# A change to a kernel

A Trainium2 kernel in Tile for eight cores. Each change is traced through the code before it is run; then its result is given, and at the end why.

## The inputs

From the reference program:

~~~python
kernel_name = 'mk_xattn_ffn_d1_seqx_r8_a5a2f4'
~~~

The reference program's inputs, by name, type and shape, before any split over the cores:

~~~text
x: bfloat16 [4, 256, 256]
ctx_512: bfloat16 [4, 512, 64]
L0_xattn_Wq: bfloat16 [256, 256]
L0_xattn_Wkv_expand: bfloat16 [512, 64]
L0_xattn_Wout: bfloat16 [256, 256]
L0_ffn_gate_w: bfloat16 [16, 256]
L0_ffn_w_gate: bfloat16 [16, 256, 176]
L0_ffn_w_up: bfloat16 [16, 256, 176]
L0_ffn_w_down: bfloat16 [16, 176, 256]
L0_ffn_sw_gate: bfloat16 [256, 352]
L0_ffn_sw_up: bfloat16 [256, 352]
L0_ffn_sw_down: bfloat16 [352, 256]
~~~

## The kernel

This version passes the check below.

~~~python
from contextlib import ExitStack
import ml_dtypes
import numpy as np
import concourse.bass as bass
from concourse import mybir
F32 = mybir.dt.float32
BF = mybir.dt.bfloat16
ALU = mybir.AluOpType
ACT = mybir.ActivationFunctionType
BIG = 3.0e38
E = mybir.EngineType
def input_shard_spec():
    b = (("core_a", "core_b"), None, None)
    return {"x": b, "ctx_512": b}
def _consts():
    bf = ml_dtypes.bfloat16
    p = np.arange(128)
    bundle = np.zeros((128, 8 + 256), np.float32)
    bundle[:, 0:8] = p[:, None] // 16 == np.arange(8)[None, :]
    for eg in range(2):
        for e in range(16):
            bundle[e, 8 + eg * 128:8 + (eg + 1) * 128] = 8 * eg + p // 16 == e
    mask = np.zeros((128, 2, 64), np.float32)
    for h in range(2):
        mask[:, h, :] = p[:, None] <= 2 * np.arange(64)[None, :] + h
    amat = np.zeros((128, 8, 8, 128), np.float32)
    for c in range(8):
        b, h = c // 2, c % 2
        for r in range(8):
            rb, rh = r // 2, r % 2
            if rb < b:
                amat[:, c, r, :] = 1.0
            elif rb == b:
                amat[:, c, r, :] = 2 * p[:, None] + rh < 2 * p[None, :] + h
    return np.eye(128).astype(bf), bundle.astype(bf), mask.astype(bf), amat.reshape(128, 8, 1024).astype(bf)
def kernel(tc, ins, outs):
    nc = tc.nc
    x, ctx = ins["x"], ins["ctx_512"]
    wq, wkv, wo = ins["L0_xattn_Wq"], ins["L0_xattn_Wkv_expand"], ins["L0_xattn_Wout"]
    gw, wg, wu, wd = ins["L0_ffn_gate_w"], ins["L0_ffn_w_gate"], ins["L0_ffn_w_up"], ins["L0_ffn_w_down"]
    sg, su, sd = ins["L0_ffn_sw_gate"], ins["L0_ffn_sw_up"], ins["L0_ffn_sw_down"]
    out = outs[0]
    c_i, c_b, c_mask, c_a = _consts()
    d_i = nc.inline_tensor(c_i, name="cident")
    d_b = nc.inline_tensor(c_b, name="cbundle")
    d_mask = nc.inline_tensor(c_mask, name="cmask")
    d_a = nc.inline_tensor(c_a, name="camat")
    with ExitStack() as es:
        cp = es.enter_context(tc.sbuf_pool(name="cst", bufs=1))
        lp = es.enter_context(tc.sbuf_pool(name="loop", bufs=2))
        psT = es.enter_context(tc.psum_pool(name="psT", bufs=2))
        psB = es.enter_context(tc.psum_pool(name="psB", bufs=4))
        psO = es.enter_context(tc.psum_pool(name="psO", bufs=1))
        es.enter_context(tc.manual_schedule(engines={E.PE, E.Activation, E.DVE, E.Pool, E.SP}))
        def sb(shape, dt, name):
            return cp.tile(shape, dt, name=name)
        def tr_bank():
            return psT.tile([128, 1024], BF, name="tr")
        def big():
            return psB.tile([128, 512], F32, name="big")
        x2 = sb([128, 2, 256], BF, "x2")
        nc.sync.dma_start(out=x2[:], in_=x[0].rearrange("(i two) c -> i two c", two=2))
        ident = sb([128, 128], BF, "ident")
        nc.scalar.dma_start(out=ident[:], in_=d_i[:, :])
        wq_s = sb([128, 2, 256], BF, "wq_s")
        nc.sync.dma_start(out=wq_s[:], in_=wq.rearrange("(t p) c -> p t c", p=128))
        wkv_s = sb([128, 4, 64], BF, "wkv_s")
        nc.scalar.dma_start(out=wkv_s[:], in_=wkv.rearrange("(t p) c -> p t c", p=128))
        ctx_s = sb([128, 2, 64], BF, "ctx_s")
        nc.sync.dma_start(out=ctx_s[:], in_=ctx[0, 0:256, :].rearrange("(t p) c -> p t c", p=128))
        bun = sb([128, 264], BF, "bun")
        nc.sync.dma_start(out=bun[:], in_=d_b[:, :])
        hm = bun[:, 0:8]
        mask2 = sb([128, 2, 64], BF, "mask2")
        nc.sync.dma_start(out=mask2[:], in_=d_mask[:, :, :])
        gw_s = sb([16, 256], BF, "gw_s")
        nc.sync.dma_start(out=gw_s[:], in_=gw[:, :])
        wo_s = sb([128, 2, 256], BF, "wo_s")
        nc.sync.dma_start(out=wo_s[:], in_=wo.rearrange("(t p) c -> p t c", p=128))
        sg_s = sb([128, 2, 384], BF, "sg_s")
        su_s = sb([128, 2, 384], BF, "su_s")
        wgr = sb([128, 16, 352], BF, "wgr")
        wur = sb([128, 16, 352], BF, "wur")
        wg_s = sb([128, 2, 16, 176], BF, "wg_s")
        wu_s = sb([128, 2, 16, 176], BF, "wu_s")
        wd_s = sb([128, 25, 256], BF, "wd_s")
        eps = sb([128, 1], F32, "eps")
        nc.gpsimd.memset(eps[:], 1e-5)
        nc.scalar.preload_act_table_set("natural_log_exp_and_others")
        hsel = nc.vector.partition_id() % 2
        for t in (sg_s, su_s):
            nc.gpsimd.memset(t[:, :, 352:384], 0.0)
        nc.gpsimd.memset(wd_s[96:128, 24, :], 0.0)
        nc.sync.dma_start(out=sg_s[:, :, 0:352], in_=sg.rearrange("(p k) i -> p k i", k=2))
        nc.sync.dma_start(out=su_s[:, :, 0:352], in_=su.rearrange("(p k) i -> p k i", k=2))
        for g in range(2):
            for w_r, w in ((wgr, wg), (wur, wu)):
                nc.sync.dma_start(out=w_r[:, 8 * g:8 * g + 8, :], in_=w[8 * g:8 * g + 8].rearrange("e (p k) i -> p e (k i)", k=2))
        pid = nc.sync.partition_id()
        amat = sb([128, 8, 128], BF, "amat")
        nc.sync.dma_start(out=amat[:].rearrange("p a b -> p (a b)"), in_=d_a[:, bass.ds(pid, 1), :].rearrange("p o c -> p (o c)"))
        nc.sync.dma_start(out=wd_s[:, 22:24, :], in_=sd[0:256, :].rearrange("(j p) c -> p j c", p=128))
        nc.sync.dma_start(out=wd_s[0:96, 24, :], in_=sd[256:352, :])
        def load_wd(g):
            nc.sync.dma_start(
                out=wd_s[:, 11 * g:11 * g + 11, :],
                in_=wd[8 * g:8 * g + 8].rearrange("l (m j) c -> (l m) j c", m=16))
        load_wd(0)
        vaug = sb([128, 2, 16, 17], BF, "vaug")
        nc.gpsimd.memset(vaug[:, :, :, 16:17], 1.0)
        pt1 = [sb([128, 8, 128], BF, f"pt1_{i}") for i in range(2)]
        for i in range(2):
            nc.gpsimd.memset(pt1[i][:, :, 0:64], 0.0)
        wpad = sb([128, 128], BF, "wpad")
        nc.gpsimd.memset(wpad[:], 0.0)
        ones = sb([128, 128], BF, "ones")
        nc.gpsimd.memset(ones[:], 1.0)
        ls = sb([128, 20], F32, "ls")
        nc.gpsimd.memset(ls[:, 16:20], -BIG)
        t8 = sb([128, 8], F32, "t8")
        nc.gpsimd.memset(t8[:, 4:8], -BIG)
        def relayout(eng, w_s, w_r, e0, e1):
            o = w_s[:, :, e0:e1, :].rearrange("p k e i -> p e k i")
            i = w_r[:, e0:e1, :].rearrange("p e (k i) -> p e k i", k=2)
            (eng.copy if eng is nc.scalar else eng.tensor_copy)(o, i)
        for w_s, w_r in ((wg_s, wgr), (wu_s, wur)):
            for e0 in (0, 4):
                relayout(nc.gpsimd, w_s, w_r, e0, e0 + 4)
        relayout(nc.gpsimd, wg_s, wgr, 8, 12)
        def rstd(var, nm):
            lv = sb([128, 1], F32, nm + "lv")
            nc.scalar.activation(lv[:], var, ACT.Ln, bias=eps[:])
            rs = sb([128, 1], F32, nm + "rs")
            nc.scalar.activation(rs[:], lv[:], ACT.Exp, scale=-0.5)
            return rs
        xd = x2[:, bass.ds(hsel, 1), :].rearrange("p o c -> p (o c)")
        st1 = sb([128, 6], F32, "st1")
        nc.vector.bn_stats(st1[:], xd)
        xs = sb([128, 256], BF, "xs")
        nc.vector.tensor_copy(xs[:], xd)
        mv1 = sb([128, 2], F32, "mv1")
        nc.vector.bn_aggr(mv1[:], st1[:])
        rs1 = rstd(mv1[:, 1:2], "l1")
        xc = sb([128, 256], BF, "xc")
        nc.vector.tensor_scalar(xc[:], xs[:], mv1[:, 0:1], None, ALU.subtract)
        tq = tr_bank()
        for ot in range(2):
            for kt in range(2):
                nc.tensor.transpose(tq[:, kt * 256 + ot * 128:kt * 256 + ot * 128 + 128], wq_s[:, ot, kt * 128:(kt + 1) * 128], ident[:])
        tk = tr_bank()
        for i, src in enumerate((wkv_s[:, 0, :], wkv_s[:, 1, :], ctx_s[:, 0, :], ctx_s[:, 1, :], wkv_s[:, 2, :], wkv_s[:, 3, :])):
            nc.tensor.transpose(tk[0:64, i * 128:(i + 1) * 128], src, ident[:])
        wqT = sb([128, 2, 256], BF, "wqT")
        nc.scalar.copy(wqT[:].rearrange("p a b -> p (a b)"), tq[:, 0:512])
        dg1 = sb([128, 128], BF, "dg1")
        nc.vector.tensor_scalar(dg1[:], ident[:], rs1[:], None, ALU.mult)
        kvT = sb([64, 768], BF, "kvT")
        nc.vector.tensor_copy(kvT[:, 0:512], tk[0:64, 0:512])
        ctxT = kvT[:, 256:512]
        th = big()
        for kt in range(2):
            nc.tensor.matmul(th[:, kt * 128:(kt + 1) * 128], xc[:, kt * 128:(kt + 1) * 128], dg1[:], start=True, stop=True)
        kps = big()
        for t in range(2):
            nc.tensor.matmul(kps[:, t * 256:(t + 1) * 256], kvT[:, t * 128:(t + 1) * 128], ctxT, start=True, stop=True)
        hlT = sb([128, 2, 128], BF, "hlT")
        nc.vector.tensor_copy(hlT[:].rearrange("p a b -> p (a b)"), th[:, 0:256])
        kT = sb([128, 2, 256], BF, "kT")
        nc.scalar.copy(kT[:].rearrange("p a b -> p (a b)"), kps[:])
        qps = big()
        for ot in range(2):
            for kt in range(2):
                nc.tensor.matmul(qps[:, ot * 128:(ot + 1) * 128], wqT[:, kt, ot * 128:(ot + 1) * 128], hlT[:, kt, :], start=(kt == 0), stop=(kt == 1))
        mask = sb([128, 64], BF, "mask")
        nc.vector.tensor_copy(mask[:], mask2[:, bass.ds(hsel, 1), :].rearrange("p o c -> p (o c)"))
        qT = sb([128, 2, 128], BF, "qT")
        qx = sb([128, 2, 8, 128], BF, "qx")
        def expand(t, q4):
            nc.vector.tensor_tensor(
                qx[:, t, 4 * q4:4 * q4 + 4, :], qT[:, t, :].unsqueeze(1).broadcast_to([128, 4, 128]),
                hm[:, 4 * q4:4 * q4 + 4].unsqueeze(2).broadcast_to([128, 4, 128]), ALU.mult)
        nc.vector.tensor_copy(qT[:].rearrange("p a b -> p (a b)"), qps[:, 0:256])
        nc.scalar.copy(kvT[:, 512:768], tk[0:64, 512:768])
        oT = psO.tile([128, 16, 17], F32, name="oT")
        at = sb([128, 16, 16], BF, "at")
        atf = at[:].rearrange("p a b -> p (a b)")
        ri = sb([128, 16], F32, "ri")
        atT = sb([128, 2, 128], BF, "atT")
        woTB = sb([128, 2, 272], BF, "woTB")
        gT = sb([128, 2, 16], BF, "gT")
        xT = sb([128, 2, 128], BF, "xT")
        gsb = sb([128, 16], F32, "gsb")
        y = psO.tile([128, 272], F32, name="y")
        mb = mask[:].unsqueeze(1)
        pt0 = [sb([128, 8, 128], BF, f"pt0_{t}") for t in range(2)]
        ta = None
        def score(t, c):
            s = big()
            if c < 2:
                nc.tensor.matmul(s[:], kT[:, t, 0:128], qx[:, t, 4 * c:4 * c + 4, :].rearrange("p a b -> p (a b)"), start=True, stop=True)
                nc.scalar.activation(pt0[t][:, 4 * c:4 * c + 4, :].rearrange("p a b -> p (a b)"), s[:], ACT.Exp, scale=0.25)
            else:
                s3 = s[:].rearrange("p (a b) -> p a b", a=8)
                nc.tensor.matmul(s3, kT[:, t, 128:256], qx[:, t, :, 64:128], start=True, stop=True)
                nc.scalar.activation(pt1[t][:, :, 64:128], s3, ACT.Exp, scale=0.25)
        def causal(t, c):
            if c < 2:
                d = pt0[t][:, 4 * c:4 * c + 4, 0:64]
                nc.vector.tensor_tensor(d, d, mb.broadcast_to([128, 4, 64]), ALU.mult)
            else:
                d = pt1[t][:, :, 64:128]
                nc.vector.tensor_tensor(d, d, mb.broadcast_to([128, 8, 64]), ALU.mult)
        def pv(t):
            for j in range(8):
                h = 8 * t + j
                nc.tensor.matmul(oT[:, h, :], pt0[t][:, j, :], vaug[:, 0, h, :], start=True, stop=False)
                nc.tensor.matmul(oT[:, h, :], pt1[t][:, j, :], vaug[:, 1, h, :], start=False, stop=True)
        def norm(t):
            hs = slice(8 * t, 8 * t + 8)
            nc.vector.reciprocal(ri[:, hs], oT[:, hs, 16])
            nc.vector.tensor_tensor(at[:, hs, :], oT[:, hs, 0:16], ri[:, hs].unsqueeze(2).broadcast_to([128, 8, 16]), ALU.mult)
        expand(0, 0)
        score(0, 0)
        expand(0, 1)
        score(0, 1)
        vps = big()
        for t in range(2):
            nc.tensor.matmul(vps[:, t * 256:(t + 1) * 256], ctxT[:, t * 128:(t + 1) * 128], kvT[:, 512:768], start=True, stop=True)
        nc.vector.tensor_copy(vaug[:, :, :, 0:16], vps[:].rearrange("p (t h d) -> p t h d", t=2, h=16))
        expand(1, 0)
        score(0, 2)
        causal(0, 0)
        expand(1, 1)
        causal(0, 1)
        score(1, 0)
        tw = tr_bank()
        for ot in range(2):
            for kt in range(2):
                nc.tensor.transpose(tw[:, kt * 256 + ot * 128:kt * 256 + ot * 128 + 128], wo_s[:, ot, kt * 128:(kt + 1) * 128], ident[:])
        causal(0, 2)
        score(1, 1)
        tg = tr_bank()
        for kt in range(2):
            nc.tensor.transpose(tg[:, kt * 16:(kt + 1) * 16], gw_s[:, kt * 128:(kt + 1) * 128], ident[0:16, 0:16])
        for kt in range(2):
            nc.tensor.transpose(tg[:, 256 + kt * 128:256 + (kt + 1) * 128], xs[:, kt * 128:(kt + 1) * 128], ident[:])
        nc.vector.tensor_copy(gT[:].rearrange("p a b -> p (a b)"), tg[:, 0:32])
        score(1, 2)
        pv(0)
        causal(1, 0)
        norm(0)
        causal(1, 1)
        nc.scalar.copy(woTB[:, :, 0:256], tw[:, 0:512].rearrange("p (a b) -> p a b", a=2))
        nc.scalar.copy(xT[:].rearrange("p a b -> p (a b)"), tg[:, 256:512])
        bps = big()
        for ot in range(2):
            for ct in range(2):
                nc.tensor.matmul(bps[:, ot * 16:ot * 16 + 16], wo_s[:, ct, ot * 128:(ot + 1) * 128], gT[:, ct, :], start=(ct == 0), stop=(ct == 1))
        for ct in range(2):
            nc.tensor.matmul(bps[:, 32:48], ones[:], gT[:, ct, :], start=(ct == 0), stop=(ct == 1))
        ta = tr_bank()
        nc.tensor.transpose(ta[:, 0:128], atf[:, 0:128], ident[:])
        causal(1, 2)
        pv(1)
        nc.scalar.copy(woTB[:, :, 256:272], bps[:, 0:32].rearrange("p (a b) -> p a b", a=2))
        nc.scalar.copy(gsb[:], bps[:, 32:48])
        nc.scalar.copy(atT[:, 0, :], ta[:, 0:128])
        nc.tensor.matmul(y[:, 0:256], ident[:], xs[:], start=True, stop=False, skip_group_check=True)
        for kt in range(2):
            nc.tensor.matmul(y[:, 256:272], xT[:, kt, :], gT[:, kt, :], start=False, stop=False, skip_group_check=True)
        norm(1)
        nc.tensor.matmul(y[:], atT[:, 0, :], woTB[:, 0, :], start=False, stop=False, skip_group_check=True)
        nc.tensor.transpose(ta[:, 128:256], atf[:, 128:256], ident[:])
        nc.vector.tensor_copy(atT[:, 1, :], ta[:, 128:256])
        nc.tensor.matmul(y[:], atT[:, 1, :], woTB[:, 1, :], start=False, stop=True, skip_group_check=True)
        st2 = sb([128, 6], F32, "st2")
        nc.vector.bn_stats(st2[:], y[:, 0:256])
        mv2 = sb([128, 2], F32, "mv2")
        nc.vector.bn_aggr(mv2[:], st2[:])
        rs2 = rstd(mv2[:, 1:2], "l2")
        yb = sb([128, 256], BF, "yb")
        nc.vector.tensor_scalar(yb[:], y[:, 0:256], mv2[:, 0:1], None, ALU.subtract)
        nm = sb([128, 1], F32, "nm")
        nc.vector.tensor_scalar(nm[:], mv2[:, 0:1], -1.0, None, ALU.mult)
        dg2 = sb([128, 128], BF, "dg2")
        nc.vector.tensor_scalar(dg2[:], ident[:], rs2[:], None, ALU.mult)
        nc.vector.scalar_tensor_tensor(ls[:, 0:16], gsb[:], nm[:], y[:, 256:272], ALU.mult, ALU.add)
        hp = big()
        for kt in range(2):
            nc.tensor.matmul(hp[:, kt * 128:(kt + 1) * 128], yb[:, kt:kt + 255:2], dg2[:], start=True, stop=True)
        hT = sb([128, 2, 128], BF, "hT")
        m8 = sb([128, 8], F32, "m8")
        nc.vector.max(m8[:], ls[:, 0:16])
        nc.vector.tensor_copy(hT[:, 0, :], hp[:, 0:128])
        nc.scalar.copy(hT[:, 1, :], hp[:, 128:256])
        nc.vector.tensor_copy(t8[:, 0:4], m8[:, 0:4])
        nmx = sb([128, 1], F32, "nmx")
        nc.vector.tensor_scalar(nmx[:], m8[:, 0:1], rs2[:], -1.0, ALU.mult, ALU.mult)
        rp = sb([128, 20], F32, "rp")
        nc.vector.match_replace(rp[:], t8[:], ls[:], BIG)
        mk = sb([128, 16], BF, "mk")
        nc.vector.tensor_scalar(mk[:], rp[:, 0:16], BIG, None, ALU.is_ge)
        mall = sb([128, 8, 16], BF, "mall")
        with tc.collective(replica_groups=[list(range(8))], shared_outs=[mall[:]], sems=1) as cc:
            (recv,) = cc.sems
            inc = cc.remote_dma_broadcast_einops(mall[:], mk[:], remote_sem=recv, repeat="R p f -> S p R f")
            cc.wait_inc(recv, inc, acquire=[mall[:]])
        nc.vector.memset(wd_s[0:1, 11, 0:1], 0.0)
        load_wd(1)
        e16 = sb([128, 16], F32, "e16")
        z = sb([128, 1], F32, "z")
        nc.scalar.activation(e16[:], ls[:, 0:16], ACT.Exp, bias=nmx[:], scale=rs2[:], accum_out=z[:])
        nc.scalar.preload_act_table(ACT.Silu)
        em = sb([128, 16], F32, "em")
        s4 = sb([128, 1], F32, "s4")
        nc.vector.scalar_tensor_tensor(em[:], e16[:], 1.0, mk[:], ALU.mult, ALU.mult, accum_out=s4[:])
        for e0 in (8, 10):
            relayout(nc.vector, wu_s, wur, e0, e0 + 2)
        dn = sb([128, 1], F32, "dn")
        nc.vector.scalar_tensor_tensor(dn[:], z[:], 1e-20, s4[:], ALU.mult, ALU.add)
        for e0 in (12, 14):
            relayout(nc.vector, wu_s, wur, e0, e0 + 2)
        rd = sb([128, 1], F32, "rd")
        nc.vector.reciprocal(rd[:], dn[:])
        for e0 in (12, 14):
            relayout(nc.vector, wg_s, wgr, e0, e0 + 2)
        emr = sb([128, 16], F32, "emr")
        nc.vector.tensor_scalar(emr[:], em[:], rd[:], None, ALU.mult)
        groups = [[22, 23, 24]] + [[g * 11 + i for i in ib] for g in range(2) for ib in ((0, 1, 2, 3), (4, 5, 6, 7), (8, 9, 10))]
        wx = sb([128, 2, 128], BF, "wx")
        mids = {}
        def lhs(ws, ss, t, kt):
            if t >= 22:
                return ss[:, kt, (t - 22) * 128:(t - 21) * 128]
            g, i = t // 11, t % 11
            return ws[:, kt].rearrange("p e i -> p (e i)")[:, g * 1408 + i:g * 1408 + i + 1398:11]
        def gate_up(gi):
            ts = groups[gi]
            n = len(ts)
            ps = []
            for ws, ss in ((wg_s, sg_s), (wu_s, su_s)):
                dst = big()
                for k, t in enumerate(ts):
                    for kt in range(2):
                        nc.tensor.matmul(dst[:, k * 128:(k + 1) * 128], lhs(ws, ss, t, kt), hT[:, kt, :], start=(kt == 0), stop=(kt == 1))
                ps.append(dst)
            return ps
        def wxb(gi):
            n = len(groups[gi])
            return wx[:, groups[gi][0] // 11, :].unsqueeze(1).broadcast_to([128, n, 128])
        def silu(gi, ps):
            n = len(groups[gi])
            sl = lp.tile([128, 512], BF, name="sil")
            nc.scalar.activation(sl[:, 0:n * 128], ps[0][:, 0:n * 128], ACT.Silu)
            return sl
        def mid_first(gi, ps):
            n = len(groups[gi])
            sl = silu(gi, ps)
            m = sb([128, 4, 128], BF, f"mid{gi}")
            nc.vector.tensor_tensor(m[:, 0:n, :].rearrange("p a b -> p (a b)"), sl[:, 0:n * 128], ps[1][:, 0:n * 128], ALU.mult)
            mids[gi] = m
        def mid_weight(gi):
            n = len(groups[gi])
            m2 = sb([128, 4, 128], BF, f"midw{gi}")
            nc.vector.tensor_tensor(m2[:, 0:n, :], mids[gi][:, 0:n, :], wxb(gi), ALU.mult)
            mids[gi] = m2
        def mid_late(gi, ps):
            n = len(groups[gi])
            uw = sb([128, 4, 128], BF, f"uw{gi}")
            nc.vector.tensor_tensor(uw[:, 0:n, :], ps[1][:, 0:n * 128].rearrange("p (a b) -> p a b", a=n), wxb(gi), ALU.mult)
            sl = silu(gi, ps)
            m = sb([128, 4, 128], BF, f"mid{gi}")
            nc.vector.tensor_tensor(m[:, 0:n, :].rearrange("p a b -> p (a b)"), sl[:, 0:n * 128], uw[:, 0:n, :].rearrange("p a b -> p (a b)"), ALU.mult)
            mids[gi] = m
        def down(gi, last=False):
            ts = groups[gi]
            for k, t in enumerate(ts):
                nc.tensor.matmul(y[:, 0:256], mids[gi][:, k, :], wd_s[:, t, :], start=False, stop=(last and k == len(ts) - 1), skip_group_check=True)
        for gi in range(4):
            mid_first(gi, gate_up(gi))
        down(0)
        rk = psO.tile([128, 16, 17], F32, name="oT")
        rkf = rk[:, 0, 0:16]
        for r in range(8):
            nc.tensor.matmul(rkf, amat[:, r, :], mall[:, r, :], start=(r == 0), stop=(r == 7))
        nc.vector.scalar_tensor_tensor(wpad[:, 0:16], rkf, 127.5, emr[:], ALU.is_lt, ALU.mult)
        p4 = gate_up(4)
        tw2 = tr_bank()
        nc.tensor.transpose(tw2[:, 0:128], wpad[:], ident[:])
        wT = sb([128, 128], BF, "wT")
        nc.vector.tensor_copy(wT[:], tw2[:, 0:128])
        wxp = psO.tile([128, 16, 17], F32, name="oT")
        wxf = wxp[:].rearrange("p a b -> p (a b)")
        for eg in range(2):
            nc.tensor.matmul(wxf[:, eg * 128:(eg + 1) * 128], bun[:, 8 + eg * 128:8 + (eg + 1) * 128], wT[:], start=True, stop=True)
        nc.vector.tensor_copy(wx[:].rearrange("p a b -> p (a b)"), wxf[:, 0:256])
        mid_late(4, p4)
        p5 = gate_up(5)
        mid_weight(1)
        down(1)
        mid_weight(2)
        mid_late(5, p5)
        p6 = gate_up(6)
        down(2)
        mid_weight(3)
        mid_late(6, p6)
        down(3)
        down(4)
        down(5)
        down(6, last=True)
        yo = sb([128, 256], BF, "yo")
        nc.vector.tensor_copy(yo[:, 0:128], y[:, 0:128])
        nc.scalar.copy(yo[:, 128:256], y[:, 128:256])
        yall = sb([128, 8, 256], BF, "yall")
        with tc.collective(replica_groups=[list(range(8))], shared_outs=[yall[:]], sems=1) as cc:
            (recv,) = cc.sems
            inc = cc.remote_dma_broadcast_einops(yall[:], yo[:], remote_sem=recv, repeat="R p f -> S p R f")
            cc.wait_inc(recv, inc, acquire=[yall[:]])
        nc.sync.dma_start(out=out.rearrange("b (i h) c -> i b h c", h=2), in_=yall[:].rearrange("i (b h) c -> i b h c", h=2))
~~~

## The check

Each version is built for the chip and then run in the instruction-level simulator with its race detector on. The run must end, and the outputs must be finite and agree with the reference within bounds. A version can fail by a data race, a semaphore race, a deadlock, NaN or inf, wrong values, a read of memory that it has not written, or a refusal by the build. The simulator fills memory that was never written with NaN and refuses most reads of bytes that still belong to an earlier tile. Tile gives a tile its slot at its first write; tiles of one tag take their slots in the order in which the code first writes them, while other ready work may be reordered; a deadlock over slots is found when the kernel is built.

## Change 1, to the kernel above

~~~diff
--- before.py
+++ after.py
@@ -1,3 +1,4 @@
+import math
 from contextlib import ExitStack
 import ml_dtypes
 import numpy as np
@@ -23,6 +24,9 @@
     mask = np.zeros((128, 2, 64), np.float32)
     for h in range(2):
         mask[:, h, :] = p[:, None] <= 2 * np.arange(64)[None, :] + h
+    bias = np.zeros((128, 2, 256), np.float32)
+    for h in range(2):
+        bias[:, h, :] = np.where(np.arange(256)[None, :] <= 2 * p[:, None] + h, 0.0, -BIG)
     amat = np.zeros((128, 8, 8, 128), np.float32)
     for c in range(8):
         b, h = c // 2, c % 2
@@ -32,7 +36,7 @@
                 amat[:, c, r, :] = 1.0
             elif rb == b:
                 amat[:, c, r, :] = 2 * p[:, None] + rh < 2 * p[None, :] + h
-    return np.eye(128).astype(bf), bundle.astype(bf), mask.astype(bf), amat.reshape(128, 8, 1024).astype(bf)
+    return np.eye(128).astype(bf), bundle.astype(bf), mask.astype(bf), bias.astype(bf), amat.reshape(128, 8, 1024).astype(bf)
 def kernel(tc, ins, outs):
     nc = tc.nc
     x, ctx = ins["x"], ins["ctx_512"]
@@ -40,10 +44,11 @@
     gw, wg, wu, wd = ins["L0_ffn_gate_w"], ins["L0_ffn_w_gate"], ins["L0_ffn_w_up"], ins["L0_ffn_w_down"]
     sg, su, sd = ins["L0_ffn_sw_gate"], ins["L0_ffn_sw_up"], ins["L0_ffn_sw_down"]
     out = outs[0]
-    c_i, c_b, c_mask, c_a = _consts()
+    c_i, c_b, c_mask, c_bias, c_a = _consts()
     d_i = nc.inline_tensor(c_i, name="cident")
     d_b = nc.inline_tensor(c_b, name="cbundle")
     d_mask = nc.inline_tensor(c_mask, name="cmask")
+    d_bias = nc.inline_tensor(c_bias, name="cbias")
     d_a = nc.inline_tensor(c_a, name="camat")
     with ExitStack() as es:
         cp = es.enter_context(tc.sbuf_pool(name="cst", bufs=1))
@@ -81,8 +86,8 @@
         su_s = sb([128, 2, 384], BF, "su_s")
         wgr = sb([128, 16, 352], BF, "wgr")
         wur = sb([128, 16, 352], BF, "wur")
-        wg_s = sb([128, 2, 16, 176], BF, "wg_s")
-        wu_s = sb([128, 2, 16, 176], BF, "wu_s")
+        wg_s = [sb([128, 2, 8, 176], BF, f"wg_s{g}") for g in range(2)]
+        wu_s = [sb([128, 2, 8, 176], BF, f"wu_s{g}") for g in range(2)]
         wd_s = sb([128, 25, 256], BF, "wd_s")
         eps = sb([128, 1], F32, "eps")
         nc.gpsimd.memset(eps[:], 1e-5)
@@ -106,6 +111,8 @@
                 out=wd_s[:, 11 * g:11 * g + 11, :],
                 in_=wd[8 * g:8 * g + 8].rearrange("l (m j) c -> (l m) j c", m=16))
         load_wd(0)
+        bias = sb([128, 256], BF, "bias")
+        nc.sync.dma_start(out=bias[:], in_=d_bias[:, bass.ds(pid % 2, 1), :].rearrange("p o c -> p (o c)"))
         vaug = sb([128, 2, 16, 17], BF, "vaug")
         nc.gpsimd.memset(vaug[:, :, :, 16:17], 1.0)
         pt1 = [sb([128, 8, 128], BF, f"pt1_{i}") for i in range(2)]
@@ -119,14 +126,19 @@
         nc.gpsimd.memset(ls[:, 16:20], -BIG)
         t8 = sb([128, 8], F32, "t8")
         nc.gpsimd.memset(t8[:, 4:8], -BIG)
-        def relayout(eng, w_s, w_r, e0, e1):
-            o = w_s[:, :, e0:e1, :].rearrange("p k e i -> p e k i")
-            i = w_r[:, e0:e1, :].rearrange("p e (k i) -> p e k i", k=2)
-            (eng.copy if eng is nc.scalar else eng.tensor_copy)(o, i)
+        hmx = sb([128, 8, 128], BF, "hmx")
+        nc.gpsimd.tensor_copy(hmx[:], hm.unsqueeze(2).broadcast_to([128, 8, 128]))
+        ebase = sb([128, 16], F32, "ebase")
+        nc.gpsimd.memset(ebase[:], math.e)
+        def relayout(eng, w_s, w_r, g, e0, e1):
+            eng.tensor_copy(
+                w_s[g][:, :, e0:e1, :].rearrange("p k e i -> p e k i"),
+                w_r[:, 8 * g + e0:8 * g + e1, :].rearrange("p e (k i) -> p e k i", k=2))
         for w_s, w_r in ((wg_s, wgr), (wu_s, wur)):
             for e0 in (0, 4):
-                relayout(nc.gpsimd, w_s, w_r, e0, e0 + 4)
-        relayout(nc.gpsimd, wg_s, wgr, 8, 12)
+                relayout(nc.gpsimd, w_s, w_r, 0, e0, e0 + 4)
+        for e0 in (0, 2, 4, 6):
+            relayout(nc.gpsimd, wg_s, wgr, 1, e0, e0 + 2)
         def rstd(var, nm):
             lv = sb([128, 1], F32, nm + "lv")
             nc.scalar.activation(lv[:], var, ACT.Ln, bias=eps[:])
@@ -148,39 +160,55 @@
             for kt in range(2):
                 nc.tensor.transpose(tq[:, kt * 256 + ot * 128:kt * 256 + ot * 128 + 128], wq_s[:, ot, kt * 128:(kt + 1) * 128], ident[:])
         tk = tr_bank()
-        for i, src in enumerate((wkv_s[:, 0, :], wkv_s[:, 1, :], ctx_s[:, 0, :], ctx_s[:, 1, :], wkv_s[:, 2, :], wkv_s[:, 3, :])):
+        def kv_tr(i, src):
             nc.tensor.transpose(tk[0:64, i * 128:(i + 1) * 128], src, ident[:])
+        kv_tr(0, wkv_s[:, 0, :])
+        kv_tr(1, wkv_s[:, 1, :])
         wqT = sb([128, 2, 256], BF, "wqT")
         nc.scalar.copy(wqT[:].rearrange("p a b -> p (a b)"), tq[:, 0:512])
         dg1 = sb([128, 128], BF, "dg1")
         nc.vector.tensor_scalar(dg1[:], ident[:], rs1[:], None, ALU.mult)
-        kvT = sb([64, 768], BF, "kvT")
-        nc.vector.tensor_copy(kvT[:, 0:512], tk[0:64, 0:512])
+        th = [big() for _ in range(2)]
+        for kt in range(2):
+            nc.tensor.matmul(th[kt][:, 0:128], xc[:, kt * 128:(kt + 1) * 128], dg1[:], start=True, stop=True)
+        kv_tr(2, ctx_s[:, 0, :])
+        kv_tr(3, ctx_s[:, 1, :])
+        hlT = [sb([128, 128], BF, f"hlT{kt}") for kt in range(2)]
+        nc.vector.tensor_copy(hlT[0][:], th[0][:, 0:128])
+        nc.scalar.copy(hlT[1][:], th[1][:, 0:128])
+        kvT = sb([64, 512], BF, "kvT")
+        nc.vector.tensor_copy(kvT[:], tk[0:64, 0:512])
         ctxT = kvT[:, 256:512]
-        th = big()
-        for kt in range(2):
-            nc.tensor.matmul(th[:, kt * 128:(kt + 1) * 128], xc[:, kt * 128:(kt + 1) * 128], dg1[:], start=True, stop=True)
-        kps = big()
+        tv = tr_bank()
+        for i in range(2):
+            nc.tensor.transpose(tv[0:64, i * 128:(i + 1) * 128], wkv_s[:, 2 + i, :], ident[:])
+        wvT = sb([64, 256], BF, "wvT")
+        nc.scalar.copy(wvT[:], tv[0:64, 0:256])
+        qps = [big() for _ in range(2)]
+        qT = [sb([128, 128], BF, f"qT{t}") for t in range(2)]
+        kT = [sb([128, 256], BF, f"kT{t}") for t in range(2)]
+        kps = [None, None]
+        def q_mm(t):
+            for kt in range(2):
+                nc.tensor.matmul(qps[t][:, 0:128], wqT[:, kt, t * 128:(t + 1) * 128], hlT[kt][:], start=(kt == 0), stop=(kt == 1))
+        def k_mm(t):
+            kps[t] = big()
+            nc.tensor.matmul(kps[t][:, 0:256], kvT[:, t * 128:(t + 1) * 128], ctxT, start=True, stop=True)
+        q_mm(0)
+        k_mm(0)
+        nc.vector.tensor_copy(qT[0][:], qps[0][:, 0:128])
+        nc.scalar.copy(kT[0][:], kps[0][:, 0:256])
+        q_mm(1)
+        k_mm(1)
+        vps = big()
         for t in range(2):
-            nc.tensor.matmul(kps[:, t * 256:(t + 1) * 256], kvT[:, t * 128:(t + 1) * 128], ctxT, start=True, stop=True)
-        hlT = sb([128, 2, 128], BF, "hlT")
-        nc.vector.tensor_copy(hlT[:].rearrange("p a b -> p (a b)"), th[:, 0:256])
-        kT = sb([128, 2, 256], BF, "kT")
-        nc.scalar.copy(kT[:].rearrange("p a b -> p (a b)"), kps[:])
-        qps = big()
-        for ot in range(2):
-            for kt in range(2):
-                nc.tensor.matmul(qps[:, ot * 128:(ot + 1) * 128], wqT[:, kt, ot * 128:(ot + 1) * 128], hlT[:, kt, :], start=(kt == 0), stop=(kt == 1))
+            nc.tensor.matmul(vps[:, t * 256:(t + 1) * 256], ctxT[:, t * 128:(t + 1) * 128], wvT[:], start=True, stop=True)
         mask = sb([128, 64], BF, "mask")
-        nc.vector.tensor_copy(mask[:], mask2[:, bass.ds(hsel, 1), :].rearrange("p o c -> p (o c)"))
-        qT = sb([128, 2, 128], BF, "qT")
         qx = sb([128, 2, 8, 128], BF, "qx")
         def expand(t, q4):
             nc.vector.tensor_tensor(
-                qx[:, t, 4 * q4:4 * q4 + 4, :], qT[:, t, :].unsqueeze(1).broadcast_to([128, 4, 128]),
-                hm[:, 4 * q4:4 * q4 + 4].unsqueeze(2).broadcast_to([128, 4, 128]), ALU.mult)
-        nc.vector.tensor_copy(qT[:].rearrange("p a b -> p (a b)"), qps[:, 0:256])
-        nc.scalar.copy(kvT[:, 512:768], tk[0:64, 512:768])
+                qx[:, t, 4 * q4:4 * q4 + 4, :], qT[t][:].unsqueeze(1).broadcast_to([128, 4, 128]),
+                hmx[:, 4 * q4:4 * q4 + 4, :], ALU.mult)
         oT = psO.tile([128, 16, 17], F32, name="oT")
         at = sb([128, 16, 16], BF, "at")
         atf = at[:].rearrange("p a b -> p (a b)")
@@ -197,11 +225,11 @@
         def score(t, c):
             s = big()
             if c < 2:
-                nc.tensor.matmul(s[:], kT[:, t, 0:128], qx[:, t, 4 * c:4 * c + 4, :].rearrange("p a b -> p (a b)"), start=True, stop=True)
+                nc.tensor.matmul(s[:], kT[t][:, 0:128], qx[:, t, 4 * c:4 * c + 4, :].rearrange("p a b -> p (a b)"), start=True, stop=True)
                 nc.scalar.activation(pt0[t][:, 4 * c:4 * c + 4, :].rearrange("p a b -> p (a b)"), s[:], ACT.Exp, scale=0.25)
             else:
                 s3 = s[:].rearrange("p (a b) -> p a b", a=8)
-                nc.tensor.matmul(s3, kT[:, t, 128:256], qx[:, t, :, 64:128], start=True, stop=True)
+                nc.tensor.matmul(s3, kT[t][:, 128:256], qx[:, t, :, 64:128], start=True, stop=True)
                 nc.scalar.activation(pt1[t][:, :, 64:128], s3, ACT.Exp, scale=0.25)
         def causal(t, c):
             if c < 2:
@@ -210,11 +238,10 @@
             else:
                 d = pt1[t][:, :, 64:128]
                 nc.vector.tensor_tensor(d, d, mb.broadcast_to([128, 8, 64]), ALU.mult)
-        def pv(t):
+        def pv(t, kb):
             for j in range(8):
                 h = 8 * t + j
-                nc.tensor.matmul(oT[:, h, :], pt0[t][:, j, :], vaug[:, 0, h, :], start=True, stop=False)
-                nc.tensor.matmul(oT[:, h, :], pt1[t][:, j, :], vaug[:, 1, h, :], start=False, stop=True)
+                nc.tensor.matmul(oT[:, h, :], (pt0, pt1)[kb][t][:, j, :], vaug[:, kb, h, :], start=(kb == 0 and t == 0 and j == 0), stop=(kb == 1), skip_group_check=True)
         def norm(t):
             hs = slice(8 * t, 8 * t + 8)
             nc.vector.reciprocal(ri[:, hs], oT[:, hs, 16])
@@ -223,31 +250,33 @@
         score(0, 0)
         expand(0, 1)
         score(0, 1)
-        vps = big()
-        for t in range(2):
-            nc.tensor.matmul(vps[:, t * 256:(t + 1) * 256], ctxT[:, t * 128:(t + 1) * 128], kvT[:, 512:768], start=True, stop=True)
-        nc.vector.tensor_copy(vaug[:, :, :, 0:16], vps[:].rearrange("p (t h d) -> p t h d", t=2, h=16))
+        nc.vector.tensor_copy(qT[1][:], qps[1][:, 0:128])
+        nc.vector.tensor_copy(mask[:], mask2[:, bass.ds(hsel, 1), :].rearrange("p o c -> p (o c)"))
+        nc.scalar.copy(kT[1][:], kps[1][:, 0:256])
+        score(0, 2)
         expand(1, 0)
-        score(0, 2)
         causal(0, 0)
         expand(1, 1)
         causal(0, 1)
         score(1, 0)
+        nc.scalar.copy(vaug[:, :, :, 0:16], vps[:].rearrange("p (t h d) -> p t h d", t=2, h=16))
+        causal(0, 2)
+        score(1, 1)
         tw = tr_bank()
         for ot in range(2):
             for kt in range(2):
                 nc.tensor.transpose(tw[:, kt * 256 + ot * 128:kt * 256 + ot * 128 + 128], wo_s[:, ot, kt * 128:(kt + 1) * 128], ident[:])
-        causal(0, 2)
-        score(1, 1)
+        causal(1, 0)
+        score(1, 2)
         tg = tr_bank()
         for kt in range(2):
             nc.tensor.transpose(tg[:, kt * 16:(kt + 1) * 16], gw_s[:, kt * 128:(kt + 1) * 128], ident[0:16, 0:16])
         for kt in range(2):
             nc.tensor.transpose(tg[:, 256 + kt * 128:256 + (kt + 1) * 128], xs[:, kt * 128:(kt + 1) * 128], ident[:])
+        pv(0, 0)
+        pv(0, 1)
+        nc.tensor.matmul(y[:, 0:256], ident[:], xs[:], start=True, stop=False, skip_group_check=True)
         nc.vector.tensor_copy(gT[:].rearrange("p a b -> p (a b)"), tg[:, 0:32])
-        score(1, 2)
-        pv(0)
-        causal(1, 0)
         norm(0)
         causal(1, 1)
         nc.scalar.copy(woTB[:, :, 0:256], tw[:, 0:512].rearrange("p (a b) -> p a b", a=2))
@@ -258,48 +287,100 @@
                 nc.tensor.matmul(bps[:, ot * 16:ot * 16 + 16], wo_s[:, ct, ot * 128:(ot + 1) * 128], gT[:, ct, :], start=(ct == 0), stop=(ct == 1))
         for ct in range(2):
             nc.tensor.matmul(bps[:, 32:48], ones[:], gT[:, ct, :], start=(ct == 0), stop=(ct == 1))
+        pv(1, 0)
         ta = tr_bank()
         nc.tensor.transpose(ta[:, 0:128], atf[:, 0:128], ident[:])
-        causal(1, 2)
-        pv(1)
         nc.scalar.copy(woTB[:, :, 256:272], bps[:, 0:32].rearrange("p (a b) -> p a b", a=2))
         nc.scalar.copy(gsb[:], bps[:, 32:48])
         nc.scalar.copy(atT[:, 0, :], ta[:, 0:128])
-        nc.tensor.matmul(y[:, 0:256], ident[:], xs[:], start=True, stop=False, skip_group_check=True)
-        for kt in range(2):
-            nc.tensor.matmul(y[:, 256:272], xT[:, kt, :], gT[:, kt, :], start=False, stop=False, skip_group_check=True)
+        causal(1, 2)
+        pv(1, 1)
         norm(1)
-        nc.tensor.matmul(y[:], atT[:, 0, :], woTB[:, 0, :], start=False, stop=False, skip_group_check=True)
-        nc.tensor.transpose(ta[:, 128:256], atf[:, 128:256], ident[:])
-        nc.vector.tensor_copy(atT[:, 1, :], ta[:, 128:256])
-        nc.tensor.matmul(y[:], atT[:, 1, :], woTB[:, 1, :], start=False, stop=True, skip_group_check=True)
-        st2 = sb([128, 6], F32, "st2")
-        nc.vector.bn_stats(st2[:], y[:, 0:256])
-        mv2 = sb([128, 2], F32, "mv2")
-        nc.vector.bn_aggr(mv2[:], st2[:])
-        rs2 = rstd(mv2[:, 1:2], "l2")
-        yb = sb([128, 256], BF, "yb")
-        nc.vector.tensor_scalar(yb[:], y[:, 0:256], mv2[:, 0:1], None, ALU.subtract)
-        nm = sb([128, 1], F32, "nm")
-        nc.vector.tensor_scalar(nm[:], mv2[:, 0:1], -1.0, None, ALU.mult)
-        dg2 = sb([128, 128], BF, "dg2")
-        nc.vector.tensor_scalar(dg2[:], ident[:], rs2[:], None, ALU.mult)
-        nc.vector.scalar_tensor_tensor(ls[:, 0:16], gsb[:], nm[:], y[:, 256:272], ALU.mult, ALU.add)
-        hp = big()
-        for kt in range(2):
-            nc.tensor.matmul(hp[:, kt * 128:(kt + 1) * 128], yb[:, kt:kt + 255:2], dg2[:], start=True, stop=True)
+        def start_y():
+            for kt in range(2):
+                nc.tensor.matmul(y[:, 256:272], xT[:, kt, :], gT[:, kt, :], start=False, stop=False, skip_group_check=True)
+            nc.tensor.matmul(y[:], atT[:, 0, :], woTB[:, 0, :], start=False, stop=False, skip_group_check=True)
+        flag = sb([1, 1], mybir.dt.int32, "flag")
+        ok = sb([128, 16], BF, "ok")
+        cnt = sb([128, 1], F32, "cnt")
+        cntb = sb([128, 1], BF, "cntb")
+        def check_sums():
+            nc.vector.tensor_scalar(ok[:], oT[:, :, 16], 1e-20, None, ALU.is_ge)
+            nc.vector.scalar_tensor_tensor(ok[:], oT[:, :, 16], 1e30, ok[:], ALU.is_le, ALU.mult, accum_out=cnt[:])
+            nc.vector.tensor_copy(cntb[:], cnt[:])
+        def check_flag():
+            fp = big()
+            nc.tensor.matmul(fp[0:1, 0:1], cntb[:], ones[:, 0:1], start=True, stop=True)
+            nc.vector.tensor_scalar(flag[:], fp[0:1, 0:1], 2047.5, None, ALU.is_lt)
         hT = sb([128, 2, 128], BF, "hT")
         m8 = sb([128, 8], F32, "m8")
-        nc.vector.max(m8[:], ls[:, 0:16])
-        nc.vector.tensor_copy(hT[:, 0, :], hp[:, 0:128])
-        nc.scalar.copy(hT[:, 1, :], hp[:, 128:256])
-        nc.vector.tensor_copy(t8[:, 0:4], m8[:, 0:4])
-        nmx = sb([128, 1], F32, "nmx")
-        nc.vector.tensor_scalar(nmx[:], m8[:, 0:1], rs2[:], -1.0, ALU.mult, ALU.mult)
+        aexp = sb([128, 16], F32, "aexp")
         rp = sb([128, 20], F32, "rp")
-        nc.vector.match_replace(rp[:], t8[:], ls[:], BIG)
         mk = sb([128, 16], BF, "mk")
-        nc.vector.tensor_scalar(mk[:], rp[:, 0:16], BIG, None, ALU.is_ge)
+        st2 = sb([128, 6], F32, "st2")
+        mv2 = sb([128, 2], F32, "mv2")
+        lv2 = sb([128, 1], F32, "lv2")
+        rs2 = sb([128, 1], F32, "rs2")
+        yb = sb([128, 256], BF, "yb")
+        nm = sb([128, 1], F32, "nm")
+        dg2 = sb([128, 128], BF, "dg2")
+        def finish_y(mid=None):
+            nc.tensor.transpose(ta[:, 128:256], atf[:, 128:256], ident[:])
+            nc.vector.tensor_copy(atT[:, 1, :], ta[:, 128:256])
+            nc.tensor.matmul(y[:], atT[:, 1, :], woTB[:, 1, :], start=False, stop=True, skip_group_check=True)
+            if mid is not None:
+                mid()
+            nc.vector.bn_stats(st2[:], y[:, 0:256])
+            nc.vector.bn_aggr(mv2[:], st2[:])
+            nc.scalar.activation(lv2[:], mv2[:, 1:2], ACT.Ln, bias=eps[:])
+            nc.scalar.activation(rs2[:], lv2[:], ACT.Exp, scale=-0.5)
+            nc.scalar.preload_act_table(ACT.Silu)
+            nc.vector.tensor_scalar(yb[:], y[:, 0:256], mv2[:, 0:1], None, ALU.subtract)
+            nc.vector.tensor_scalar(nm[:], mv2[:, 0:1], -1.0, None, ALU.mult)
+            nc.vector.tensor_scalar(dg2[:], ident[:], rs2[:], None, ALU.mult)
+            nc.vector.scalar_tensor_tensor(ls[:, 0:16], gsb[:], nm[:], y[:, 256:272], ALU.mult, ALU.add)
+            hp = big()
+            for kt in range(2):
+                nc.tensor.matmul(hp[:, kt * 128:(kt + 1) * 128], yb[:, kt:kt + 255:2], dg2[:], start=True, stop=True)
+            nc.vector.max(m8[:], ls[:, 0:16])
+            nc.vector.tensor_copy(hT[:].rearrange("p a b -> p (a b)"), hp[:, 0:256])
+            nc.vector.tensor_copy(t8[:, 0:4], m8[:, 0:4])
+            nc.vector.tensor_scalar(aexp[:], ls[:, 0:16], m8[:, 0:1], rs2[:], ALU.subtract, ALU.mult)
+            nc.vector.match_replace(rp[:], t8[:], ls[:], BIG)
+            nc.vector.tensor_scalar(mk[:], rp[:, 0:16], BIG, None, ALU.is_ge)
+        def exact_attention():
+            for h in range(16):
+                t, j = h // 8, h % 8
+                s = big()
+                nc.tensor.matmul(s[:, 0:256], ident[:], bias[:], start=True, stop=False)
+                nc.tensor.matmul(s[:, 0:256], qx[:, t, j, :], kT[t][:], start=False, stop=True)
+                mx = lp.tile([128, 1], F32, name="mx")
+                nc.vector.reduce_max(mx[:], s[:, 0:256], axis=mybir.AxisListType.X)
+                nx = lp.tile([128, 1], F32, name="nx")
+                nc.vector.tensor_scalar(nx[:], mx[:], -0.25, None, ALU.mult)
+                pr = lp.tile([128, 256], BF, name="pr")
+                nc.scalar.activation(pr[:], s[:, 0:256], ACT.Exp, bias=nx[:], scale=0.25)
+                tp = tr_bank()
+                for kb in range(2):
+                    nc.tensor.transpose(tp[:, kb * 128:(kb + 1) * 128], pr[:, kb * 128:(kb + 1) * 128], ident[:])
+                pT = lp.tile([128, 256], BF, name="pT")
+                nc.vector.tensor_copy(pT[:], tp[:, 0:256])
+                for kb in range(2):
+                    nc.tensor.matmul(oT[:, h, :], pT[:, kb * 128:(kb + 1) * 128], vaug[:, kb, h, :], start=(kb == 0 and h == 0), stop=(kb == 1), skip_group_check=True)
+        start_y()
+        check_sums()
+        finish_y(check_flag)
+        unsafe = nc.values_load(flag[0:1, 0:1], engines=[E.PE, E.Activation, E.DVE], min_val=0, max_val=1)
+        with tc.If(unsafe > 0):
+            exact_attention()
+            norm(0)
+            norm(1)
+            ta = tr_bank()
+            nc.tensor.transpose(ta[:, 0:128], atf[:, 0:128], ident[:])
+            nc.vector.tensor_copy(atT[:, 0, :], ta[:, 0:128])
+            nc.tensor.matmul(y[:, 0:256], ident[:], xs[:], start=True, stop=False, skip_group_check=True)
+            start_y()
+            finish_y()
         mall = sb([128, 8, 16], BF, "mall")
         with tc.collective(replica_groups=[list(range(8))], shared_outs=[mall[:]], sems=1) as cc:
             (recv,) = cc.sems
@@ -308,24 +389,22 @@
         nc.vector.memset(wd_s[0:1, 11, 0:1], 0.0)
         load_wd(1)
         e16 = sb([128, 16], F32, "e16")
+        nc.gpsimd.tensor_tensor(e16[:], ebase[:], aexp[:], ALU.pow)
+        for e0 in (0, 2, 4, 6):
+            relayout(nc.gpsimd, wu_s, wur, 1, e0, e0 + 2)
         z = sb([128, 1], F32, "z")
-        nc.scalar.activation(e16[:], ls[:, 0:16], ACT.Exp, bias=nmx[:], scale=rs2[:], accum_out=z[:])
-        nc.scalar.preload_act_table(ACT.Silu)
+        ez = sb([128, 16], F32, "ez")
         em = sb([128, 16], F32, "em")
         s4 = sb([128, 1], F32, "s4")
-        nc.vector.scalar_tensor_tensor(em[:], e16[:], 1.0, mk[:], ALU.mult, ALU.mult, accum_out=s4[:])
-        for e0 in (8, 10):
-            relayout(nc.vector, wu_s, wur, e0, e0 + 2)
         dn = sb([128, 1], F32, "dn")
-        nc.vector.scalar_tensor_tensor(dn[:], z[:], 1e-20, s4[:], ALU.mult, ALU.add)
-        for e0 in (12, 14):
-            relayout(nc.vector, wu_s, wur, e0, e0 + 2)
         rd = sb([128, 1], F32, "rd")
-        nc.vector.reciprocal(rd[:], dn[:])
-        for e0 in (12, 14):
-            relayout(nc.vector, wg_s, wgr, e0, e0 + 2)
         emr = sb([128, 16], F32, "emr")
-        nc.vector.tensor_scalar(emr[:], em[:], rd[:], None, ALU.mult)
+        def weights():
+            nc.vector.scalar_tensor_tensor(em[:], e16[:], 1.0, mk[:], ALU.mult, ALU.mult, accum_out=s4[:])
+            nc.vector.scalar_tensor_tensor(ez[:], e16[:], 1e-20, e16[:], ALU.mult, ALU.min, accum_out=z[:])
+            nc.vector.tensor_tensor(dn[:], z[:], s4[:], ALU.add)
+            nc.vector.reciprocal(rd[:], dn[:])
+            nc.vector.tensor_scalar(emr[:], em[:], rd[:], None, ALU.mult)
         groups = [[22, 23, 24]] + [[g * 11 + i for i in ib] for g in range(2) for ib in ((0, 1, 2, 3), (4, 5, 6, 7), (8, 9, 10))]
         wx = sb([128, 2, 128], BF, "wx")
         mids = {}
@@ -333,7 +412,7 @@
             if t >= 22:
                 return ss[:, kt, (t - 22) * 128:(t - 21) * 128]
             g, i = t // 11, t % 11
-            return ws[:, kt].rearrange("p e i -> p (e i)")[:, g * 1408 + i:g * 1408 + i + 1398:11]
+            return ws[g][:, kt].rearrange("p e i -> p (e i)")[:, i:i + 1398:11]
         def gate_up(gi):
             ts = groups[gi]
             n = len(ts)
@@ -376,7 +455,9 @@
             ts = groups[gi]
             for k, t in enumerate(ts):
                 nc.tensor.matmul(y[:, 0:256], mids[gi][:, k, :], wd_s[:, t, :], start=False, stop=(last and k == len(ts) - 1), skip_group_check=True)
-        for gi in range(4):
+        mid_first(0, gate_up(0))
+        weights()
+        for gi in range(1, 4):
             mid_first(gi, gate_up(gi))
         down(0)
         rk = psO.tile([128, 16, 17], F32, name="oT")
@@ -409,8 +490,7 @@
         down(5)
         down(6, last=True)
         yo = sb([128, 256], BF, "yo")
-        nc.vector.tensor_copy(yo[:, 0:128], y[:, 0:128])
-        nc.scalar.copy(yo[:, 128:256], y[:, 128:256])
+        nc.scalar.copy(yo[:], y[:, 0:256])
         yall = sb([128, 8, 256], BF, "yall")
         with tc.collective(replica_groups=[list(range(8))], shared_outs=[yall[:]], sems=1) as cc:
             (recv,) = cc.sems
~~~

### Trace

1. Hunks in order.
- `_consts`: adds `bias` [128,2,256] and `d_bias`.
- `wg_s`, `wu_s`: each becomes two tiles [128,2,8,176].
- New SBUF: `bias` loaded at `pid % 2`, `hmx`, `ebase`. `relayout` takes `g`; more of it runs on Pool.
- Projections: `th`, `qps`, `kps`, `hlT`, `qT`, `kT` split per half, `tv`/`wvT` replace part of `tk`/`kvT`. Tags `big` (4 banks) and `tr` (2 banks).
- `pv(t, kb)` with one `start`; reordered attention; `y` opened earlier.
- `check_sums`, `check_flag`, `values_load`, a `tc.If` with `exact_attention`, and `finish_y`.
- Softmax of the gate by Pool `pow`; `weights()` after `mid_first(0)`.
- `lhs` indexes `ws[g]`; `yo` is one ScalarE copy.

2. Tag `big`. First writes in code order: th0, th1, qps0, kps0 fill four slots. qps1 needs th0, read by `tensor_copy(hlT[0][:], ...)`, printed earlier. kps1 needs th1, read by the ScalarE copy, earlier. vps takes qps0's slot after `qT[0]` is copied; s(0,0) takes kps0's after `kT[0]`. Is s(0,1) stuck, since qps1, kps1 and vps are still unread in code order? s(0,0) is read by its Exp before s(0,1) is written, so one slot frees. Even if PE waited for qps1 instead, the DVE copy of `qT[1]` follows `expand(0, 1)`, which needs no later PE work. From score(0,2) on, qps1 and kps1 are freed as well. bps, fp and hp each follow released tiles. No cycle.

3. Tag `tr`: tq, tk, tv, tw, tg, ta. tv needs tq's slot, read by the `wqT` copy. tw needs tk's, read by the `kvT` copy. tg needs tv's, read by `wvT`. ta needs tw's, read by the `woTB[:, :, 0:256]` copy printed before ta. In the If, tp alternates over slots whose readers precede. `finish_y` names `ta` from the enclosing function, so the second call uses the tile made in the If. Banks: 2 + 4 + 2 (`oT`, `y`, 1088 bytes each) = 8.

4. Written bits in `oT`. `start=(kb == 0 and t == 0 and j == 0)`: would head 8 add to stale data? The Trainium skill's PSUM page says that a first matmul clears the bits of the whole bank over its quadrants, and later matmuls overwrite where a bit is clear. pv(0,0) h=0 clears all 272 columns' bits; h=1..7 overwrite; pv(0,1) adds; pv(1,0) finds columns 136..271 clear and overwrites; pv(1,1) adds. M is 128, so all quadrants are covered. In the exact path, h=0 clears again; h=1, kb=0 overwrites and kb=1 adds. Sound.

5. Bits in `y`. `y[:, 0:256]` starts and clears the bank; `y[:, 256:272]` overwrites at kt=0 and adds at kt=1; both `atT` products add. `down` later adds to set bits. The If repeats the start, so either path leaves a full sum.

6. Operands ahead of `pv`. pv(0,0) needs causal(0,0) and (0,1), both printed before, and `vaug`, copied on ScalarE after score(1,0). pv(0,1) needs causal(0,2), before it. pv(1,0) needs causal(1,0) and (1,1), before it. pv(1,1) follows causal(1,2). `mask` is now copied after `qT[1]`; the first causal is later on the same DVE queue. The ones column of `vaug` and zero halves of `pt1` come from Pool memsets as before.

7. PE against DVE. PE runs pv(0,*), the `y` start, bps, pv(1,0), ta. bps waits for `gT`, which on DVE follows causal(1,0) alone. norm(0) waits for pv(0,1), already ahead on PE. pv(1,0) waits for causal(1,1) after norm(0). No cycle.

8. Split tiles. `kvT` holds 512 columns: Wk at 0..255, `ctxT` at 256..511, filled from tk columns 0..511 by four transposes. `wvT` takes tv 0..255. vps is [128,256] per t. `lhs`: `i:i + 1398:11` gives 128 columns, ending at 10 + 127*11 = 1407 of 1408. `relayout` for g=1 covers `wg_s[1]` and `wu_s[1]` experts 0..7 in pairs; for g=0 in fours. Every byte read by gate_up is written.

9. Pool. Queue: memsets, `hmx` (waits for `bun`), ebase, relayouts, later `pow`, then relayouts of `wu_s[1]`. Can `weights()` hang? It waits for `pow`, which waits for `aexp`; that is in `finish_y`, earlier on DVE. If the collective waits on Pool, it depends on `mk`, also earlier. gate_up(4) waits for the last relayouts, which need only `wur`. All three `pow` operands are fp32 in SBUF, which Pool may access. The Trainium skill does not list `pow` for GpSimd; no printed line contradicts it.

10. Values. `aexp` = (ls − max)·rs2 ≤ 0, so e^aexp lies in (0,1]. Two fp32 pointer scalars share a dtype, as required. `ez` = min(1e-20·e, e) = 1e-20·e, and z sums it; the removed code formed the same z·1e-20 + s4. Would `accum_out` reduce by `min`? The passing `em` line with op1 mult needed a sum: a product with `mk` zeros would give zero and break dn. So it adds; s4 ≥ 1 from the maximum, and dn is safe anyhow.

11. Flag. Each `ok` row sums to 16, exact in bf16; the matmul with ones gives 2048; `is_lt 2047.5` gives 0. `scalar_tensor_tensor` has one PSUM input and reads `ok` in place, elementwise. Usual scores give sums in 1e-20..1e30, and the old kernel passed without maximum subtraction, so the branch is normally skipped.

12. The If. Body engines: PE, ScalarE, DVE, the three named in `values_load`. Does any Pool or SP instruction stand in it? `exact_attention`, `norm`, `start_y`, `finish_y` hold none. `bias` is written by SP before; -3e38 fits bf16. Every tile that the body writes and that is read afterwards (`mk`, `hT`, `aexp`, `y`) is written before the If as well, so a skipped branch leaves no hole. Silu is preloaded at the end of both paths' ScalarE work. Semaphore balance over the branch is Tile's own.

13. `rk` reuses tag `oT`; its last readers are `check_sums` and the branch, both earlier. New SBUF is about 5 KiB plus small tiles, far from the limit given tiles near 120 KiB.

14. Weighing. No step met a failure. The riskiest new access is `pv` without `start` on heads 1 to 15, closed by the bank-wide clear of h=0; next comes the runtime If, whose body touches just the engines loaded with the flag. Some doubt stays with the branch's handling by the builder and with `pow`. The forecast is a pass.

Verdict before the run: it passes the check (chance of passing: 80 in 100).

### Result

The version passed the check.

## Why change 1 passed

A near version produced NaN or inf:

~~~text
concourse.bass_interp.WorkerFailure: Worker process crashed during simulation: 1 (exit code 1), 2 (exit code 1), 3 (exit code 1), 4 (exit code 1), 5 (exit code 1), 6 (exit code 1), 7 (exit code 1), 8 (exit code 1)
Worker 1 raised bass_rust.NonfiniteError: ri_251 has 7168 nonfinite elements, 43.75%
(The other workers' errors are in this exception's `raised`, and on stderr.)
~~~

From that version to this one:

~~~diff
--- before.py
+++ after.py
@@ -242,5 +242,5 @@
             for j in range(8):
                 h = 8 * t + j
-                nc.tensor.matmul(oT[:, h, :], (pt0, pt1)[kb][t][:, j, :], vaug[:, kb, h, :], start=(kb == 0), stop=(kb == 1), skip_group_check=True)
+                nc.tensor.matmul(oT[:, h, :], (pt0, pt1)[kb][t][:, j, :], vaug[:, kb, h, :], start=(kb == 0 and t == 0 and j == 0), stop=(kb == 1), skip_group_check=True)
         def norm(t):
             hs = slice(8 * t, 8 * t + 8)
@@ -367,5 +367,5 @@
                 nc.vector.tensor_copy(pT[:], tp[:, 0:256])
                 for kb in range(2):
-                    nc.tensor.matmul(oT[:, h, :], pT[:, kb * 128:(kb + 1) * 128], vaug[:, kb, h, :], start=(kb == 0), stop=(kb == 1))
+                    nc.tensor.matmul(oT[:, h, :], pT[:, kb * 128:(kb + 1) * 128], vaug[:, kb, h, :], start=(kb == 0 and h == 0), stop=(kb == 1), skip_group_check=True)
         start_y()
         check_sums()
~~~

The place most likely to break is `oT`. All 16 heads share one PSUM bank, and change 1 splits each head's two products, so that `pv(0, 0)` runs all eight heads before `pv(0, 1)` adds the second key block. The deciding rule is from the Trainium skill's PSUM page: a matmul that starts a group clears the written bits of the whole bank over its quadrants, and a later one overwrites where the bit is clear.

The line that keeps it right is `start=(kb == 0 and t == 0 and j == 0)`: one clear, at head 0. Other heads find clear bits at kb=0, overwrite, set their bits, and add at kb=1.

The near version had `start=(kb == 0)`. Head 7's start cleared the bits of heads 0 to 6, and head 15's start those of heads 8 to 14, so their kb=1 products overwrote instead of adding. Columns 0:64 of `pt1` are zero, so 64 of 128 queries lost their whole sum and `reciprocal` met zero. That is 7/8 of the heads times 1/2 of the queries, 43.75%, exactly the share that the message gives for `ri`. In the other changed line each head's two matmuls are adjacent, so its old flags likely did no harm; not run alone.

The kernel before the change also started every head, but issued both products back to back.

On a chip. No chip run of this version is shown, and a pass in the simulator leaves that open.

The trace in hindsight. Step 4 decided it: it traced the single `start` through heads 0 to 15 and the bank-wide clear, the very point on which the near version failed. Step 7 is false in "follows causal(1,0) alone": on DVE `gT` also stands behind `causal(0, 2)` and earlier work, and it waits for `tg`; no cycle follows. Step 2 named `vps` as unread but did not follow it to its release: its reader is printed after `score(1, 0)`; slots freed earlier serve that score, and the pass shows that no deadlock arose. The pass also settles that the build accepts `pow` on Pool and the `If`. Whether the branch was taken is not shown, so its arithmetic may be not run. Step 10's `accum_out` summing was inferred from an older line; the pass agrees with it, but hardly tests the `min` line, whose `z` is at most 1.6e-19 beside an `s4` of at least 1.

To carry over. When a change interleaves accumulation groups that share one PSUM bank and quadrant, trace the written bits matmul by matmul: a later group's start must not fall between another group's first and last product.
